# A change to a kernel

A Trainium2 kernel in raw Bass. Each change is traced through the code before it is run; then its result is given, and at the end why.

## The inputs

From the reference program:

~~~python
kernel_name = 'mk_gps_d2_gnn_r16_9e2c30'
~~~

The reference program's inputs, by name, type and shape:

~~~text
x: float32 [3125, 256]
src: int32 [100000]
dst: int32 [100000]
L0_gnn_Wq: float32 [2, 256, 256]
L0_gnn_Wk: float32 [2, 256, 256]
L0_gnn_Wv: float32 [2, 256, 256]
L0_gnn_Wo: float32 [2, 256, 256]
L0_gnn_ln_g: float32 [2, 256]
L0_gnn_ln_b: float32 [2, 256]
L0_gnn_w1: float32 [256, 1024]
L0_gnn_b1: float32 [1024]
L0_gnn_w2: float32 [1024, 256]
L0_gnn_b2: float32 [256]
L0_mix_w_qkv: float32 [768, 256, 5]
L0_mix_bn_gamma: float32 [768]
L0_mix_bn_beta: float32 [768]
L0_mix_w_dw: float32 [768, 1, 5]
L0_mix_w_pw: float32 [768, 32, 1]
L0_mix_w_res: float32 [256, 512, 1]
L0_mix_b_res: float32 [256]
L0_ffn_attention_mask: float32 [8, 1, 1, 256]
L0_ffn_wr: float32 [256, 1]
L0_ffn_br: float32 [1]
L0_ffn_w1: float32 [256, 1024]
L0_ffn_b1: float32 [1024]
L0_ffn_w2: float32 [1024, 256]
L0_ffn_b2: float32 [256]
L1_gnn_W: float32 [256, 256]
L1_mix_Wq: float32 [4, 256, 256]
L1_mix_Wk: float32 [4, 256, 256]
L1_mix_Wv: float32 [4, 256, 256]
L1_mix_Wo: float32 [4, 256, 256]
L1_mix_bo: float32 [4, 256]
L1_mix_ln1_g: float32 [4, 256]
L1_mix_ln1_b: float32 [4, 256]
L1_mix_W1: float32 [4, 256, 1024]
L1_mix_b1: float32 [4, 1024]
L1_mix_W2: float32 [4, 1024, 256]
L1_mix_b2: float32 [4, 256]
L1_mix_ln2_g: float32 [4, 256]
L1_mix_ln2_b: float32 [4, 256]
L1_ffn_W_gat: float32 [256, 16]
L1_ffn_att_src: float32 [4, 4]
L1_ffn_att_dst: float32 [4, 4]
L1_ffn_b_gat: float32 [16]
L1_ffn_ln_gamma: float32 [16]
L1_ffn_ln_beta: float32 [16]
L1_ffn_W1: float32 [4, 256, 512]
L1_ffn_b1: float32 [4, 512]
L1_ffn_W2: float32 [4, 512, 256]
L1_ffn_b2: float32 [4, 256]
L1_ffn_edge_index: int32 [2, 65536]
~~~

## The kernel

This version passes the check below. Parts that the changes do not touch are left out, as marked.

~~~python
from contextlib import ExitStack, contextmanager
import math
import numpy as np
import concourse.bass as bass
from concourse import mybir
F32 = mybir.dt.float32
I32 = mybir.dt.int32
BF16 = mybir.dt.bfloat16
ALU = mybir.AluOpType
ACT = mybir.ActivationFunctionType
AX = mybir.AxisListType.X
N, D, E = 3125, 256, 100000
P = 125
NT = N // P
ET = E // P
NV = 832
HEADS, DK = 8, 32
ROW = 2 * D
WIDE = HEADS * (DK + 1) + 1
GG = 4
GROUPS = NV // GG
BIG = 1.0e30
SLOTS = 4
TAIL = 112
EC = 65536 // 128
LOWS, HIGHS, WINDOWS, LAST = 64, 49, 25, 3135
TILES, CHUNKS, PAD = 544, 32, 4095 << 12
# ... lines 28 to 34 stand in the diff
ATANH_MAX = 0.5 * math.log((1.0 + MAXNORM) / (1.0 - MAXNORM))
class Names:
    pass
class Fetch:
    def __init__(self, nc, name):
        self.sem, self.due = nc.alloc_semaphore("fetched_" + name), 0
    def start(self, eng, pairs):
        for dst, dram in pairs:
# ... lines 43 to 46 left out
def fetching(*sets):
    def side(block, s):
        @block.sync
        def _(sp):
            for fetch, pairs in sets:
                fetch.start(sp, pairs)
    return side
def together(*sides):
    def side(block, s):
        for one in sides:
            one(block, s)
    return side
COUNT = [0]
@contextmanager
def phase(nc, g, *names):
    COUNT[0] += 1
    sems = [nc.alloc_semaphore(f"{n}_{COUNT[0]}") for n in names]
    with nc.Block() as block:
        yield block, dict(zip(names, sems))
    nc.clear_and_free_semaphores(sems)
    nc.all_engine_barrier()
# ... lines 68 to 74 left out
def before(eng, sem, t, unit=1, more=0, light=False):
# ... lines 76 to 80 left out
class Steps:
    def __init__(self, eng, sem, t=None, per=0):
        self.eng, self.sem, self.t, self.per, self.n = eng, sem, t, per, 0
    def __call__(self, ins):
        self.n += 1
        ins.then_inc(self.sem, 1)
        hold(self.eng, self.sem, self.n if self.t is None else self.t * self.per + self.n)
    def end(self):
        assert self.t is None or self.n == self.per, (self.n, self.per)
# ... lines 90 to 107 left out
    def sb(name, shape, dt=F32):
# ... lines 109 to 114 left out
    g.ident = sb("ident", [128, 128])
# ... lines 116 to 120 left out
    g.cat = sb("cat", [128, 2 * MIX + 64])
# ... lines 122 to 125 left out
    g.stat = sb("stat", [P, 8 * NT])
# ... lines 127 to 129 left out
    g.places = view(38400, E2 // 128).bitcast(I32)
# ... lines 131 to 137 left out
    g.h1 = sb("h1", [128, 2 * MIX])
# ... lines 139 to 141 left out
    g.ps = ctx.enter_context(nc.psum_tensor("ps", [128, 8, 512], F32))
# ... lines 143 to 145 left out
    g.mlp_w, g.proj_w, g.out_w, g.conv_w, g.small_a, g.small_b = (
        Fetch(nc, n) for n in ("mlp", "proj", "out", "conv", "small_a", "small_b"))
    g.h_back = [nc.alloc_semaphore(f"h_back{n}") for n in range(5)]
    g.proj = view(36608, 1536)
    return g
def constants(nc, g):
    with phase(nc, g, "made", "filled", "step") as (block, s):
# ... lines 153 to 159 left out
        def _(pool):
            nc.gpsimd.iota(it, [[1, 128]], base=0, channel_multiplier=0).then_inc(s["made"], 1)
            nc.gpsimd.iota(lane_i, [[1, 1]], base=0, channel_multiplier=1).then_inc(s["made"], 1)
            nc.gpsimd.memset(g.ident[:, :], 0.0).then_inc(s["made"], 1)
            nc.gpsimd.memset(g.ones[:, :], 1.0).then_inc(s["made"], 1)
            nc.gpsimd.memset(g.unit[:, :], 1.0).then_inc(s["made"], 1)
            nc.gpsimd.memset(g.eps[:, :], 1e-5).then_inc(s["made"], 1)
            nc.gpsimd.memset(g.ones_b, 1.0).then_inc(s["made"], 1)
            pool.wait_ge(s["made"], 7)
            nc.gpsimd.affine_select(out=g.ident[:, :], in_=g.ident[:, :], compare_op=ALU.not_equal, fill=1.0,
                                    base=0, pattern=[[-1, 128]], channel_multiplier=1).then_inc(s["filled"], 1)
        @block.vector
        def _(dve):
            V = nc.vector
            step = Steps(dve, s["step"])
            dve.wait_ge(s["made"], 7)
# ... lines 176 to 187 left out
def plan_visits(nc, g, src, dst, d, x, low, first_weights):
# ... lines 189 to 225 left out
    with phase(nc, g, "loaded", "iotas", "step", "key_ready", "key_stored", "key_back", "tau_ready", "gathered",
# ... lines 227 to 241 left out
        def _(sp):
# ... lines 243 to 258 left out
            sp.wait_ge(s["made"], 1)
# ... lines 260 to 283 left out
        def _(dve):
            step = Steps(dve, s["step"])
# ... lines 286 to 329 left out
            V.scalar_tensor_tensor(inn, df, 1.0, inn, ALU.add, ALU.mult).then_inc(s["made"], 1)
# ... lines 331 to 373 left out
def layernorm(nc, g, x, out, gamma=None, beta=None, side=None, counted=False):
    O3 = None if out is None else out.rearrange("p (t n) -> p t n", t=NT)
    mean, var, rstd, shift = (g.stat[:, k * NT:(k + 1) * NT] for k in range(4))
# ... lines 377 to 380 left out
    with phase(nc, g, "step", "counted", "var_ready", "std_ready", "ready", "scaled", "loaded", "side_a", "side_b") as (block, s):
# ... lines 382 to 385 left out
            def _(sp):
                sp.dma_start(g.o[:, 0:D], gamma.partition_broadcast(P)).then_inc(s["loaded"], 16)
                sp.dma_start(g.o[:, D:2 * D], beta.partition_broadcast(P)).then_inc(s["loaded"], 16)
        @block.vector
        def _(dve):
            step = Steps(dve, s["step"])
# ... lines 392 to 405 left out
            V.scalar_tensor_tensor(shift, mean, -1.0, rstd, ALU.mult, ALU.mult).then_inc(s["ready"], 1)
# ... lines 407 to 409 left out
            if gamma is not None:
                dve.wait_ge(s["loaded"], 32)
                for n in range(NT // 5):
                    five = O3[:, 5 * n:5 * n + 5, :]
# ... lines 414 to 423 left out
        def _(act):
# ... lines 425 to 429 left out
            with act.Fori(0, (NT - half) // 5) as i:
                for n in range(5):
                    t = i * 5 + (half + n)
                    nc.scalar.activation(col(out, t, D), col(x, t, D), ACT.Identity, bias=col(shift, t),
                                         scale=col(rstd, t)).then_inc(s["scaled"], 1)
# ... lines 435 to 440 left out
def tile_pass(nc, g, src, nk, outs, loads, finish, scale=None, shift=None, affine=None, hidden=None, bias=False, tables=None,
# ... lines 442 to 449 left out
    h1 = g.h1[:, 0:8 * P].rearrange("p (j r) -> p j r", r=P)
    def up(j):
# ... lines 452 to 494 left out
                act.sem_inc(s["taken"], 2)
# ... lines 496 to 609 left out
                split_bias(nc, g, Steps(dve, s["step"])).then_inc(s["bias"], 2)
# ... lines 611 to 615 left out
    V, (hi, rest, mid) = nc.vector, g.bias_parts
# ... lines 617 to 624 left out
def pair_pass(nc, g, src, H, func, finish, ready, scale=None, shift=None, affine=None, side=None, weave=None,
# ... lines 626 to 632 left out
    h1 = [g.h1[:, j * wide:(j + 1) * wide] if j < 6 else g.cat[:, 1024 + (j - 6) * wide:1024 + (j - 5) * wide] for j in range(nj)]
    def up(j):
# ... lines 635 to 645 left out
    with phase(nc, g, "staged", "turned", "fetched", "up", "act", "down", "kept", "side_a", "side_b", "step", "bias") as (block, s):
# ... lines 647 to 673 left out
        def _(pe):
            places = Places(weave.sum_pair if weave else None)
# ... lines 676 to 712 left out
        def _(dve):
            places = Places(weave.add_pair if weave else None)
# ... lines 715 to 728 left out
            split_bias(nc, g, Steps(dve, s["step"])).then_inc(s["bias"], 1)
# ... lines 730 to 741 left out
class Scatter:
    BATCH = 8
    def __init__(self, nc, rows, places, values):
        self.nc, self.rows, self.places, self.values = nc, rows.rearrange("(n o) -> n o", o=1), places, values
        self.landed = [nc.alloc_semaphore(f"placed{n}_{COUNT[0]}") for n in range(2)]
        self.given = self.base = 0
    def take(self, count):
        first, self.given = self.given, self.given + count
        assert self.given <= EC, self.given
        return first
    def send(self, pool, first, count):
        B = self.BATCH
        for c in range(first, first + count):
            n = c // B
            if c % B == 0 and n >= 2:
                pool.wait_ge(self.landed[n % 2], 16 * B * (n // 2))
            self.nc.gpsimd.indirect_dma_start(self.rows, bass.IndirectOffsetOnAxis(self.places[:, c - self.base:c - self.base + 1], 0),
                                              self.values[:, c - self.base:c - self.base + 1], None).then_inc(self.landed[n % 2], 16)
# ... lines 760 to 767 left out
            def _(sp):
                self.saved.start(sp, [(self.dram[:, n, :], ap[:, EC - TAIL:EC]) for n, ap in enumerate((self.places, self.values))])
        return side
    def bring_back(self, sp, at):
        self.base, self.places, self.values = EC - TAIL, at[:, 0:TAIL].bitcast(I32), at[:, TAIL:2 * TAIL].bitcast(I32)
        self.again.start(sp, [(ap, self.dram[:, n, :]) for n, ap in enumerate((self.places, self.values))])
    def beside(self, count):
        first = self.take(count)
        def side(block, s):
            @block.gpsimd
            def _(pool):
                self.send(pool, first, count)
        return side
# ... lines 781 to 788 left out
    def along(self, count, progress, marks):
        first = self.take(count)
        def side(block, s):
            @block.gpsimd
            def _(pool):
                self.send_along(pool, first, count, s[progress], marks)
        return side
# ... lines 796 to 806 left out
        self.marks = [g.view(at + (3 + n) * EC, EC) for n in range(2)]
# ... lines 808 to 810 left out
        self.count, self.first, self.through = (g.view(at + 128 + 64 * n, 64) for n in range(3))
# ... lines 812 to 819 left out
    def counted(self, V, sem, first=0, last=None):
# ... lines 821 to 830 left out
        first = self.first[:, 0:n]
# ... lines 832 to 913 left out
class RankByHigh(Ranking):
# ... lines 915 to 921 left out
            def _(sp):
                scatter.all_landed(sp)
                sp.dma_start(self.packed, d.by_low.rearrange("(p c) -> p c", p=128)).then_inc(s["loaded"], 16)
            @block.gpsimd
            def _(pool):
                self.triangle(pool, s["tri"])
            @block.vector
            def _(dve):
                V = nc.vector
                step = Steps(dve, s["step"])
                dve.wait_ge(s["loaded"], 16)
                step(V.tensor_scalar(high_i, self.packed, 18, None, ALU.logical_shift_right))
                step(V.tensor_copy(self.key, high_i))
# ... lines 935 to 948 left out
    def add_pair(self, t, place):
        V, q = self.nc.vector, 3 * t + place
# ... lines 951 to 955 left out
        n, places = q - 29, 44
# ... lines 957 to 969 left out
def add_into(ps, dst, coef, width=D):
# ... lines 971 to 975 left out
def split_k(dram, nk):
    return dram.rearrange("(k p) n -> p k n", k=nk)
def w3(buf, nk, n):
    return buf[:, 0:nk * n].rearrange("p (k n) -> p k n", k=nk)
def copy_into(ps, dst, rows=None):
# ... lines 981 to 1004 left out
def mix(nc, g, xn, x, w_qkv, gamma, beta, w_dw, w_pw, w_res, b_res, scatter, next_weights):
# ... lines 1006 to 1013 left out
        def _(act):
            nc.scalar.activation(g.b2, xn, ACT.Square).then_inc(s["squared"], 1)
            act.wait_ge(s["summed"], 1)
            nc.scalar.activation(nq, n2, ACT.Sqrt).then_inc(s["rooted"], 1)
            act.wait_ge(s["ready"], 1)
            nc.scalar.activation(za, n2, ACT.Ln, bias=1.0, scale=1.0)
            nc.scalar.activation(zb, n2, ACT.Ln, bias=1.0, scale=-1.0).then_inc(s["logged"], 1)
# ... lines 1021 to 1023 left out
            step = Steps(dve, s["step"])
# ... lines 1025 to 1029 left out
            V.tensor_scalar(n2, nq, MAXNORM, None, ALU.min).then_inc(s["ready"], 1)
# ... lines 1031 to 1042 left out
        def _(act):
            act.sem_inc(s["staged"], 1)
            with act.Fori(0, NT) as t:
                before(act, s["turned"], t)
                nc.scalar.activation(g.stage[:, 0:D], col(xn, t, D), ACT.Copy, scale=col(s1, t)).then_inc(s["staged"], 1)
# ... lines 1048 to 1050 left out
            pe.sem_inc(s["made"], 1)
# ... lines 1052 to 1066 left out
        def _(dve):
            dve.sem_inc(s["fetched"], 1)
            dve.sem_inc(s["kept"], 1)
            with dve.Fori(0, NT) as t:
                this(dve, s["turned"], t)
                before(dve, s["made"], t)
                nc.vector.tensor_copy(hT, psT).then_inc(s["fetched"], 1)
                this(dve, s["made"], t)
                nc.vector.tensor_copy(H3[:, 0:4, bass.ds(t * P, P)], psA)
                nc.vector.tensor_copy(H3[:, 4:6, bass.ds(t * P, P)], psB).then_inc(s["kept"], 1)
# ... lines 1077 to 1083 left out
        def _(sp):
            for a, b in ((gb, gamma), (bb, beta), (dw, w_dw[2])):
                sp.dma_start(a, b.rearrange("(j p) -> p j", p=128), allow_slow_non_contiguous=True).then_inc(s["loaded"], 16)
            sp.dma_start(brw, b_res.partition_broadcast(P)).then_inc(s["loaded"], 16)
            sp.dma_start(w3(g.w2, 4, D), split_k(w_res, 4)).then_inc(s["loaded"], 16)
            sp.wait_ge(s["zeroed"], 1)
            for q in range(4):
                sp.dma_start(BD[32 * q:32 * q + 32, :, 32 * q:32 * q + 32], w_pw[q]).then_inc(s["placed"], 16)
# ... lines 1092 to 1108 left out
            step = Steps(dve, s["step"])
# ... lines 1110 to 1121 left out
            V.tensor_tensor(sh, bb, sh, ALU.subtract).then_inc(s["ready"], 1)
# ... lines 1123 to 1126 left out
    with ExitStack() as ctx:
        small = g.cat[0:P, 2 * MIX:2 * MIX + 64]
        cat = [g.cat[0:P, 0:2 * MIX], g.h1[0:P, :]]
# ... lines 1130 to 1136 left out
        with phase(nc, g, "taken", "turned", "sq1", "nn1", "sq2", "nn2", "cat_ready", "sq3", "nn3", "out_ready",
# ... lines 1138 to 1182 left out
            def _(act):
                for q in (s["sq1"], s["nn1"], s["sq2"], s["nn2"], s["sq3"], s["nn3"], s["ofetched"], s["taken"]):
                    act.sem_inc(q, 1)
                def take(t, u):
                    two_before(act, s["turned"], t)
                    nc.scalar.copy(hjT[u], H3[:, :, bass.ds(t * P, P)]).then_inc(s["taken"], 1)
# ... lines 1189 to 1270 left out
        def _(act):
            nc.scalar.activation(sq, FT, ACT.Square).then_inc(s["squared"], 1)
            act.wait_ge(s["summed"], 1)
            nc.scalar.activation(nq, n2, ACT.Sqrt).then_inc(s["rooted"], 1)
            act.wait_ge(s["rooted"], 1)
            nc.scalar.activation(za, nq, ACT.Tanh).then_inc(s["tanhed"], 1)
# ... lines 1277 to 1279 left out
            step = Steps(dve, s["step"])
# ... lines 1281 to 1292 left out
        def _(dve):
            program(nc.vector, Steps(dve, s["step"]))
def graph_attention_layer(nc, g, d, Wo, gam, bet, upcoming, scatter, first):
    ps = [[g.ps[0:P, 2 + m + 3 * u, 0:D] for u in range(2)] for m in range(3)]
    wts = [g.w1[:, 0:512], g.w1[:, 512:1024], g.w1[:, 1024:1536]]
    rows = [g.h1[0:P, u * ROW:(u + 1) * ROW] for u in range(2)]
    rest = [g.o[:, u * D:(u + 1) * D] for u in range(2)]
    marks = {}
# ... lines 1301 to 1320 left out
        step = Steps(V, marks["cut"], t, 3)
# ... lines 1322 to 1330 left out
    tile_pass(nc, g, g.h, 2, [(mm_weights(wts[m], D), ps[m]) for m in range(3)], [], split, tables=[(d.kv, rows)], side=side,
              ready=[g.proj_w], also=keep_rows)
# ... lines 1333 to 1338 left out
        def _(sp):
            g.out_w.start(sp, [(w3(g.h1, 2, D), split_k(Wo, 2))])
            if first:
                scatter.bring_back(sp, g.w2)
            for n, back in enumerate(g.h_back):
                sp.dma_start(g.h[:, n * 5 * D:(n + 1) * 5 * D], d.h_kept[:, n * 5 * D:(n + 1) * 5 * D]).then_inc(back, 16)
            for fetch, pairs in upcoming:
                fetch.start(sp, pairs)
        if first:
            @block.scalar
            def _(act):
                act.wait_ge(s["counted"], 1)
                nc.scalar.activation(g.coef[:, 2 * NT:3 * NT], g.coef[:, NT:2 * NT], ACT.Sqrt).then_inc(s["rooted"], 1)
# ... lines 1352 to 1354 left out
            step = Steps(dve, s["step"])
# ... lines 1356 to 1368 left out
        def _(pool):
            nc.gpsimd.dma_start(g.x, d.x_kept).then_inc(s["side_b"], 16)
            pool.wait_ge(s["side_b"], 16)
    down = [g.ps[0:P, 4 + u, 0:D] for u in range(2)]
    add = add_into(down, g.h, g.unit)
# ... lines 1374 to 1381 left out
            def _(pool):
                scatter.again.wait(pool)
                scatter.send(pool, at, count)
# ... lines 1385 to 1388 left out
def edge_attention(nc, g, d):
# ... lines 1390 to 1404 left out
    cat = g.cat
# ... lines 1406 to 1409 left out
    spread = cat[0:HEADS, 1191:1227]
# ... lines 1411 to 1428 left out
    with phase(nc, g, "set", "chain", "one_hot", "picked", "multiplied", "reduced", "turned", "x_kept", "ended", "crossed",
# ... lines 1430 to 1435 left out
        def _(pool):
            for k in range(GROUPS):
                if k >= RG:
                    pool.wait_ge(s["weighed"], k - RG + 1)
                for j in range(GG):
                    v = k * GG + j
                    nc.gpsimd.indirect_dma_start(ring[k % RG][:, j, :], None, d.kv,
                                                 bass.IndirectOffsetOnAxis(g.srcv[:, v:v + 1], 0)).then_inc(got[k % RG], 16)
# ... lines 1444 to 1458 left out
        def _(dve):
# ... lines 1460 to 1489 left out
            def hot(k):
# ... lines 1491 to 1493 left out
                V.tensor_tensor(oh[k % 2].rearrange("p (j n) -> p j n", j=GG), g.iota[0:P, 0:P].unsqueeze(1).to_broadcast(wide),
                                g.relv[:, k * GG:(k + 1) * GG].unsqueeze(2).to_broadcast(wide), ALU.is_equal).then_inc(s["hot"], 1)
            def weigh(k):
# ... lines 1497 to 1501 left out
                V.tensor_tensor(heads(ms[k % 2])[:, :, :, 0:DK],
                                ring[k % RG][:, :, D:ROW].rearrange("p j (h c) -> p j h c", c=DK),
                                a.unsqueeze(3).to_broadcast([P, GG, HEADS, DK]), ALU.mult).then_inc(s["weighed"], 1)
            def local_ends(b):
# ... lines 1506 to 1510 left out
                V.tensor_tensor(ends, local[:, P - 1:P + 1].unsqueeze(2).to_broadcast([128, 2, VB]),
                                g.own_visit.unsqueeze(1).to_broadcast([128, 2, VB]), ALU.mult).then_inc(s["ended"], 1)
            def carry(b):
# ... lines 1514 to 1523 left out
                V.tensor_scalar(drops, g.ident[0:HEADS, 0:HEADS], drop, None, ALU.mult).then_inc(s["carried"], 1)
            def shift(b):
# ... lines 1526 to 1532 left out
                V.tensor_tensor(low, xT, top, ALU.subtract).then_inc(s["shifted"], 1)
            def rescale(b):
# ... lines 1535 to 1539 left out
                if b:
                    dve.wait_ge(s["zeroed"], b * VB)
                bank = flat[0:P, bass.ds(at[0], WIDE - 1)].rearrange("p (h c) -> p h c", c=DK + 1)
                V.tensor_tensor(bank, bank, factor.unsqueeze(2).to_broadcast([P, HEADS, DK + 1]), ALU.mult).then_inc(s["rescaled"], 1)
# ... lines 1544 to 1566 left out
        def _(pe):
# ... lines 1568 to 1586 left out
            def turn(b):
# ... lines 1588 to 1590 left out
                nc.tensor.transpose(psX, score[b % 2], g.ident[0:P, 0:P]).then_inc(s["turned"], 1)
# ... lines 1592 to 1594 left out
            def select(b):
                pe.wait_ge(s["carried"], b + 1)
                nc.tensor.matmul(psS, g.head_own, spread, start=True, stop=True).then_inc(s["selected"], 1)
            def turn_back(b):
                pe.wait_ge(s["shifted"], b + 1)
                nc.tensor.transpose(psA, low, g.ident[:, :]).then_inc(s["turned_back"], 1)
            def factor_row(b):
                pe.wait_ge(s["carried"], b + 1)
                pe.wait_ge(s["shifted"], b + 1)
                nc.tensor.matmul(psF, g.ones[0:HEADS, 0:P], drops, start=True, stop=True).then_inc(s["f_made"], 1)
            def add_up(k):
# ... lines 1606 to 1613 left out
                for j in range(GG):
                    if k * GG + j >= 2:
                        pe.wait_ge(s["zeroed"], k * GG + j - 1)
                    nc.tensor.matmul(flat[0:P, bass.ds(at[j], WIDE)], oh[k % 2][:, j * P:(j + 1) * P], ms[k % 2][:, j, :], start=False,
                                     stop=True, skip_group_check=True).then_inc(s["summed"], 1)
# ... lines 1619 to 1635 left out
        def _(act):
# ... lines 1637 to 1642 left out
            def factors(b):
# ... lines 1644 to 1647 left out
                nc.scalar.activation(factor, psF, ACT.Exp, scale=first_row).then_inc(s["factors"], 1)
            def weights(b):
# ... lines 1650 to 1652 left out
                nc.scalar.activation(weight, psA, ACT.Exp, scale=SCALE).then_inc(s["weights"], 1)
                if b >= 2:
                    act.wait_ge(s["z_kept"], SG * (b - 1))
                nc.scalar.activation(weight_z[b % 2], psA, ACT.Exp, scale=SCALE).then_inc(s["weights_z"], 1)
            def evict(k):
# ... lines 1658 to 1666 left out
                for j in range(GG):
# ... lines 1668 to 1670 left out
                    nc.scalar.copy(flat[0:P, bass.ds(clean[j], WIDE)], zeros[:, 0:WIDE]).then_inc(s["zeroed"], 1)
                    nc.scalar.copy(g.sums_all[:, bass.ds(home[j], WIDE)], flat[0:P, bass.ds(bank[j], WIDE)]).then_inc(s["evicted"], 1)
            def keep_z(k):
# ... lines 1674 to 1678 left out
                nc.scalar.copy(heads(ms[k % 2])[:, :, :, DK], a).then_inc(s["z_kept"], 1)
# ... lines 1680 to 1695 left out
def routed_ffn(nc, g, a, d, scatter):
    xn, x = g.h, g.x
    layernorm(nc, g, x, xn, side=together(scatter.beside(12), fetching(
        (g.mlp_w, big_weights(g, a["L0_ffn_w1"], a["L0_ffn_w2"])), (g.small_b, small_weights(g, a["L0_ffn_b1"], a["L0_ffn_b2"])))))
# ... lines 1700 to 1704 left out
    def take(n):
        at[0] += n
        return g.view(at[0] - n, n, P)
# ... lines 1708 to 1713 left out
    marks, through, zeros, tri = take(2 * NT), take(NT), take(NT), take(P)
    products, X3 = (b.rearrange("p (t n) -> p t n", t=NT) for b in (g.b2, xn))
    with phase(nc, g, "loaded", "step", "tri", "counted", "summed", "marked", "placed") as (block, s):
        @block.gpsimd
        def _(pool):
            nc.gpsimd.affine_select(out=tri, in_=g.ones[0:P, 0:P], compare_op=ALU.is_gt, fill=0.0, base=0, pattern=[[1, P]],
                                    channel_multiplier=-1).then_inc(s["tri"], 1)
        scatter.beside(40)(block, s)
        @block.sync
        def _(sp):
            sp.dma_start(wr, a["L0_ffn_wr"].rearrange("n o -> (n o)").partition_broadcast(P)).then_inc(s["loaded"], 16)
            sp.dma_start(br, a["L0_ffn_br"].partition_broadcast(P)).then_inc(s["loaded"], 16)
        @block.tensor
        def _(pe):
            for n in range(8):
                pe.wait_ge(s["counted"], n + 1)
                nc.tensor.matmul(g.ps[0:P, n % 2, 0:16], g.ones[0:P, 0:P], count, start=True, stop=True).then_inc(s["summed"], 1)
            pe.wait_ge(s["marked"], 1)
            pe.wait_ge(s["tri"], 1)
            nc.tensor.matmul(g.ps[0:P, 2, 0:2 * NT], g.ones[0:P, 0:P], marks, start=True, stop=True)
            nc.tensor.matmul(g.ps[0:P, 3, 0:NT], tri, marks[:, NT:2 * NT], start=True, stop=True).then_inc(s["placed"], 1)
        @block.vector
        def _(dve):
            V = nc.vector
            step = Steps(dve, s["step"])
# ... lines 1739 to 1754 left out
            def search(key, at, first, n0):
                step(V.memset(at, first))
                for n, size in enumerate((4096.0, 256.0, 16.0, 1.0)):
# ... lines 1758 to 1760 left out
                    V.tensor_reduce(count, cmp, AX, ALU.add).then_inc(s["counted"], 1)
# ... lines 1762 to 1771 left out
            V.tensor_scalar(marks[:, 0:NT], low, base[:, 1:2], None, ALU.is_gt)
            V.tensor_scalar(marks[:, NT:2 * NT], low, base[:, 1:2], None, ALU.is_equal).then_inc(s["marked"], 1)
            dve.wait_ge(s["placed"], 1)
            step(V.tensor_reduce(less, g.ps[0:P, 2, 0:NT], AX, ALU.add))
            step(V.tensor_copy(above, g.ps[0:P, 2, NT:2 * NT]))
            step(V.tensor_tensor_scan(through, above, zeros, 0.0, ALU.add, ALU.max))
            step(V.tensor_tensor(through, through, above, ALU.subtract))
            step(V.scalar_tensor_tensor(through, through, less, g.ps[0:P, 3, 0:NT], ALU.add, ALU.add))
            step(V.scalar_tensor_tensor(below, through, float(K1), marks[:, NT:2 * NT], ALU.is_lt, ALU.mult))
            step(V.tensor_tensor(below, below, marks[:, 0:NT], ALU.add))
# ... lines 1782 to 1788 stand in the diff
def mixer_out(g, a, l):
    return [(w3(g.cat[:, 1024:1536], 2, D), split_k(a["L1_mix_Wo"][l], 2))]
def mixer_small(g, a, l):
    return per_row(g, a["L1_mix_ln1_g"][l], a["L1_mix_ln1_b"][l]) + [(g.brow[:, :], a["L1_mix_bo"][l].partition_broadcast(3))]
def before_layer(g, a, l):
    return fetching((g.small_a, mixer_small(g, a, l)), (g.out_w, mixer_out(g, a, l)),
                    (g.mlp_w, big_weights(g, a["L1_mix_W1"][l], a["L1_mix_W2"][l])))
def graph_convolution(nc, g, a, d, scatter):
    layernorm(nc, g, g.x, g.h, side=together(scatter.beside(12), before_layer(g, a, 0)))
    ps = [g.ps[0:P, 4 + u, 0:D] for u in range(2)]
# ... lines 1799 to 1811 stand in the diff
        step = Steps(V, marks["cut"], t, 3)
        step(V.tensor_scalar(hi, ps[u], col(g.dinv, t), None, ALU.mult))
        step(V.scalar_tensor_tensor(rest[u], ps[u], col(g.dinv, t), hi, ALU.mult, ALU.subtract))
        step(V.tensor_copy(mid, rest[u]))
        step.end()
        return V.tensor_tensor(lo, rest[u], mid, ALU.subtract)
    tile_pass(nc, g, g.h, 2, [(mm_weights(g.cat, D), ps)], [], to_table, ready=[g.conv_w],
              tables=[(d.pieces, pieces)], side=side)
    return Convolution(nc, g, d, scatter)
class Convolution:
    RG = 3
    def __init__(self, nc, g, d, scatter):
        self.nc, self.g, self.d, self.scatter = nc, g, d, scatter
        self.acc = g.x
        W = 3 * D
        self.rows = [g.view(32000 + n * W // 2, W // 2, P).bitcast(BF16) for n in range(self.RG * GG)]
        self.oh = [g.cat[0:P, 256 * n:256 * n + 250].bitcast(BF16) for n in range(2)]
        self.bank = [g.ps[0:P, 6 + n, :] for n in range(2)]
# ... lines 1830 to 1834 left out
        def _(dve):
            self.nc.vector.memset(self.acc, 0.0)
            self.one_hots(0)
            self.one_hots(1)
    def one_hots(self, k):
        g, wide = self.g, [P, GG, P]
        self.nc.vector.tensor_tensor(self.oh[k % 2].rearrange("p (j n) -> p j n", j=GG),
                                     g.iota[0:P, 0:P].unsqueeze(1).to_broadcast(wide),
                                     g.relv[:, k * GG:(k + 1) * GG].unsqueeze(2).to_broadcast(wide), ALU.is_equal).then_inc(self.hot, 1)
    def beside(self, pairs, places=0, last=False, behind=0):
# ... lines 1845 to 1847 left out
        first, end = self.fetched, max(self.fetched, min(GROUPS, self.planned // 2 + self.RG - behind))
# ... lines 1849 to 1871 left out
    def woven(self, each, more=()):
        pairs = (NT + 1) // 2 if each == 0 else each * NT
        return Woven(self, self.planned - pairs - len(more), each, more)
# ... lines 1875 to 1879 left out
            def _(sp):
                self.scatter.all_landed(sp)
            @block.vector
            def _(dve):
                V = nc.vector
                step = Steps(dve, s["step"])
                A3 = self.acc.rearrange("p (t n) -> p t n", t=NT)
                dve.wait_ge(self.added, NV)
                step(V.tensor_tensor(A3, A3, g.dinv[:, :].unsqueeze(2).to_broadcast([P, NT, D]), ALU.mult))
                step(V.tensor_tensor(self.acc, self.acc, y, ALU.add))
                dve.wait_ge(self.back, 16)
                step(V.tensor_tensor(g.x, self.acc, old, ALU.add))
# ... lines 1892 to 1895 left out
        self.conv, self.each, self.more = conv, each, more
# ... lines 1897 to 1927 left out
        _, home = nc.values_load_multi_w_load_instructions(
            g.act_steer[:, k * 2 * GG + GG + 2 * (q % 2):k * 2 * GG + GG + 2 * (q % 2) + 2], engines=[dve.engine], min_val=0,
            max_val=(NT - 1) * D, skip_runtime_bounds_check_because="a window clamped below NT, times 256")
# ... lines 1931 to 1937 left out
            c.one_hots(k + 2)
def linear_attention(nc, g, a, d, l, conv):
    y = g.h
    q, k, v = g.b2, g.b3, g.b4
    side = conv.beside(0, places=2, behind=2 if l else 0)
    layernorm(nc, g, y, None, side=together(side, before_layer(g, a, l)) if l else side, counted=l > 0)
    ps = [[g.ps[0:P, 2 + 2 * u + m // 2, (m % 2) * D:(m % 2 + 1) * D] for u in range(2)] for m in range(3)]
# ... lines 1945 to 2019 stand in the diff
                                     skip_group_check=True)
                    nc.tensor.matmul(g.ps[:, 4 + c, 0:128], g.ones[0:P, :], kt, start=False, stop=False, skip_group_check=True)
            for c in range(2):
                nc.tensor.matmul(g.ps[:, 2 + c, 0:128], z, z, start=False, stop=True, skip_group_check=True)
                ins = nc.tensor.matmul(g.ps[:, 4 + c, 0:128], z, z, start=False, stop=True, skip_group_check=True)
            ins.then_inc(s["made"], 1)
            pe.wait_ge(s["ready"], 1)
            g.out_w.wait(pe)
            for c in range(2):
                ins = nc.tensor.matmul(g.ps[:, c, 0:D], ctxT[:, c, :], wo[:, c * D:(c + 1) * D], start=True, stop=True)
            ins.then_inc(s["fused"], 1)
        @block.vector
# ... lines 2032 to 2050 stand in the diff
def transformer(nc, g, a, d, conv):
    y = g.h
    for l in range(4):
        linear_attention(nc, g, a, d, l, conv)
        layernorm(nc, g, y, None, side=together(conv.beside(0, places=2, behind=2), fetching(
            (g.small_b, small_weights(g, a["L1_mix_b1"][l], a["L1_mix_b2"][l]) + per_row(g, a["L1_mix_ln2_g"][l], a["L1_mix_ln2_b"][l])))),
                  counted=True)
        upcoming = (g.proj_w, mixer_proj(g, a, l + 1)) if l < 3 else (
            g.conv_w, [(w3(g.cat[:, 1536:1568], 2, 16), split_k(a["L1_ffn_W_gat"], 2))])
        side = together(conv.beside(2 * NT + len(MORE), places=INMLP, last=l == 3, behind=2 if l < 3 else 0), fetching(upcoming))
        mlp(nc, g, y, 1024, ACT.Gelu, y, g.unit, ready=[g.mlp_w, g.small_b], affine=(g.vec[:, 32:34], g.vec[:, 34:36]),
            scale=g.stat[:, 2 * NT:3 * NT], shift=g.stat[:, 3 * NT:4 * NT], side=side,
            weave=conv.woven(2, MORE), stats=y if l < 3 else None)
# ... lines 2064 to 2074 left out
        self.rows = g.view(25760, TILES * 24).rearrange("p (t c) -> p t c", c=24)
# ... lines 2076 to 2101 left out
            def _(pool):
                nc.gpsimd.memset(seq_i[0:HEADS4, 0:1], 0)
                nc.gpsimd.memset(blk[:, 512:640], PAD).then_inc(s["blank"], 1)
# ... lines 2105 to 2126 left out
                step = Steps(dve, s["step"])
# ... lines 2128 to 2173 left out
class Lookup:
# ... lines 2175 to 2181 left out
        self.bank = [g.ps[:, 6 + n, 0:self.B * HEADS4] for n in range(2)]
# ... lines 2183 to 2205 left out
    def beside(self, e, stores):
# ... lines 2207 to 2221 left out
                def _(sp):
                    while self.fed < self.feeds_of(e):
                        self.feed(sp)
# ... lines 2225 to 2239 left out
        V, q = self.nc.vector, self.place["DVE"]
# ... lines 2241 to 2252 left out
        pe, first = nc.tensor, 2 * (q - self.LAG)
# ... lines 2254 to 2261 left out
        _, at = nc.values_load_multi_w_load_instructions(
            self.edges.at_look[:, first:first + 2], engines=[pe.engine], min_val=0, max_val=(WINDOWS - 1) * HEADS4,
            skip_runtime_bounds_check_because="a window clamped below WINDOWS, times 4")
# ... lines 2265 to 2274 left out
def edge_weights(nc, g, look):
# ... lines 2276 to 2284 left out
    ends, init, rows = g.ht[:, 0:2], g.ht[:, 4:5], g.h1[0:1, 0:512]
    psR, psC = g.ps[0:1, 6, 0:256], g.ps[:, 7, 0:1]
    with phase(nc, g, "ordered", "turned", "step", "put", "rowed", "carried", "turned_back") as (block, s):
# ... lines 2288 to 2290 left out
            step = Steps(dve, s["step"])
# ... lines 2292 to 2320 left out
        def _(pe):
# ... lines 2322 to 2325 left out
            for n in range(2):
                pe.wait_ge(s["put"], n + 1)
                nc.tensor.transpose(psR[:, 0:128], ends[:, 0:1], g.ident[:, :])
                nc.tensor.transpose(psR[:, 128:256], ends[:, 1:2], g.ident[:, :]).then_inc(s["rowed"], 1)
# ... lines 2330 to 2333 left out
    with phase(nc, g, "turned", "step", "shifted", "expd") as (block, s):
        @block.tensor
        def _(pe):
            for k in range(CS):
                ins = nc.tensor.transpose(flat[:, k * 128:(k + 1) * 128], own[:, k * 128:(k + 1) * 128], g.ident[:, :])
            ins.then_inc(s["turned"], 1)
        @block.vector
        def _(dve):
            V = nc.vector
            step = Steps(dve, s["step"])
# ... lines 2344 to 2355 left out
            V.tensor_tensor(t3, z, t3, ALU.subtract).then_inc(s["shifted"], 1)
# ... lines 2357 to 2363 left out
        def _(act):
            act.wait_ge(s["shifted"], 1)
            nc.scalar.activation(E.rows[:, :, 16:20], fwd.rearrange("p (t h) -> p t h", h=HEADS4), ACT.Exp).then_inc(s["expd"], 1)
            act.wait_ge(s["expd"], 1)
# ... lines 2368 to 2380 left out
        def _(act):
            for k in range(NC):
                rows = E.rows[:, k * CH:(k + 1) * CH, :]
                if k >= 2:
                    act.wait_ge(s["summed"], k - 1)
                nc.scalar.copy(pieces[k % 2][:, :, 0, :], rows).then_inc(s["high"], 1)
                act.wait_ge(s["rest"], k + 1)
                nc.scalar.copy(pieces[k % 2][:, :, 1, :], rows).then_inc(s["mid"], 1)
# ... lines 2389 to 2449 left out
        both = work[:, 200:400]
# ... lines 2451 to 2454 left out
            step = Steps(dve, s["step"])
# ... lines 2456 to 2476 left out
        def _(act):
            act.wait_ge(s["shifted"], 1)
            nc.scalar.activation(both, both, ACT.Exp).then_inc(s["expd"], 1)
            act.wait_ge(s["expd"], 1)
    return mine
def experts(nc, g, a, d, out):
    H, EX = HEADS4, EX4
# ... lines 2484 to 2494 left out
    layernorm(nc, g, x, xn, side=weights_of(0))
# ... lines 2496 to 2499 left out
    ps = [g.ps[0:P, 4 + u, 0:16] for u in range(2)]
# ... lines 2501 to 2504 left out
        def _(pool):
            nc.gpsimd.dma_start(d.x_kept, x).then_inc(s["side_b"], 16)
            pool.wait_ge(s["side_b"], 16)
# ... lines 2508 to 2532 left out
            step = Steps(dve, s["step"])
# ... lines 2534 to 2553 left out
    for e in range(EX):
        beside = together(weights_of(e + 1), look.beside(e, homes[e] is None)) if e + 1 < EX else look.beside(e, False)
# ... lines 2556 to 2566 left out
    def take(n):
        at[0] += n
        return g.view(at[0] - n, n, P)
# ... lines 2570 to 2575 left out
        def _(sp):
            for n, b in enumerate((a["L1_ffn_b_gat"], a["L1_ffn_ln_gamma"], a["L1_ffn_ln_beta"])):
                sp.dma_start(par[:, 16 * n:16 * n + 16], b.partition_broadcast(P)).then_inc(s["loaded"], 16)
        @block.gpsimd
        def _(pool):
            nc.gpsimd.memset(lower, 0.0).then_inc(s["lowset"], 1)
            pool.wait_ge(s["lowset"], 1)
            for n in range(1, EX):
                nc.gpsimd.memset(lower[:, n * EX:n * EX + n], 1.0).then_inc(s["lowset"], 1)
        @block.scalar
        def _(act):
            act.wait_ge(s["var"], 1)
            nc.scalar.activation(q1, v1, ACT.Sqrt, bias=g.eps[0:P, :], scale=1.0 / 16).then_inc(s["std"], 1)
            act.wait_ge(s["shifted"], 1)
            nc.scalar.activation(ex, scr, ACT.Exp).then_inc(s["expd"], 1)
# ... lines 2591 to 2593 left out
            step = Steps(dve, s["step"])
# ... lines 2595 to 2642 left out
        def _(sp):
            for n in range(NT // TS):
                sp.wait_ge(s["mixed"], EX * TS * (n + 1))
                sp.dma_start(out[n * TS * P:(n + 1) * TS * P, :].rearrange("(t p) n -> p t n", p=P),
                             total[:, n * TS * D:(n + 1) * TS * D].rearrange("p (t n) -> p t n", t=TS)).then_inc(s["written"], 16)
            sp.wait_ge(s["written"], 16 * (NT // TS))
# ... lines 2649 to 2663 left out
    def dram(name, shape, dt=F32):
        return nc.dram_tensor(name, shape, dt, kind="Internal").ap()
# ... lines 2666 to 2681 left out
        layernorm(nc, g, g.x, g.h, side=together(by_low.beside(12), by_low.keep_tail(d.tail)))
# ... lines 2683 to 2692 left out
        mlp(nc, g, g.h, 1024, ACT.Relu, g.x, g.unit, ready=[g.mlp_w, g.small_b], weave=rank)
# ... lines 2694 to 2728 left out
~~~

## The check

Each version is built for the chip and then run in the instruction-level simulator with its race detector on. The run must end, and the outputs must be finite and agree with the reference within bounds. A version can fail by a data race, a semaphore race, a deadlock, NaN or inf, wrong values, a read of memory that it has not written, or a refusal by the build. The simulator fills memory that was never written with NaN and refuses most reads of bytes that still belong to an earlier tile.

## Change 1, to the kernel above

~~~diff
--- before.py
+++ after.py
@@ -28,7 +28,7 @@
 FILLED = 537
 HEADS4, EX4 = 4, 4
 MORE = tuple(t for t in range(NT) if t % 3 != 1)[:16]
-INQKV, SOFT, CTX, INOUT, INMLP = 9, 18, 18, 10, 18
+INQKV, SOFT, INOUT, INMLP = 9, 24, 10, 20
 MIX = 768
 E2 = 65536
 MAXNORM = float(np.float32(1.0) - np.float32(1e-5))
@@ -1782,7 +1782,7 @@
             step(V.tensor_tensor(g.coef[:, 0:NT], below, wt, ALU.mult))
             step(V.tensor_tensor(x, x, xn, ALU.add))
     mlp(nc, g, xn, 1024, ACT.Gelu_apprx_tanh, x, g.coef[:, 0:NT], ready=[g.mlp_w, g.small_b],
-        side=together(scatter.along(130, "up", range(0, 4 * (NT + 1) // 2)), fetching((g.conv_w, [(w3(g.cat[:, 0:512], 2, D), split_k(a["L1_gnn_W"], 2))]),
+        side=together(scatter.along(140, "up", range(0, 4 * (NT + 1) // 2)), fetching((g.conv_w, [(w3(g.cat[:, 0:512], 2, D), split_k(a["L1_gnn_W"], 2))]),
                                                     (g.proj_w, mixer_proj(g, a, 0)))))
 def mixer_proj(g, a, l):
     return proj_weights(g.proj, [a["L1_mix_" + w][l] for w in ("Wq", "Wk", "Wv")])
@@ -1799,13 +1799,13 @@
     pieces = [g.o[:, u * 384:(u + 1) * 384].bitcast(BF16) for u in range(2)]
     rest = [g.h1[0:P, u * D:(u + 1) * D] for u in range(2)]
     marks = {}
-    first = scatter.take(10)
+    first = scatter.take(40)
     def side(block, s):
         marks["cut"] = s["side_a"]
         @block.gpsimd
         def _(pool):
             nc.gpsimd.dma_start(d.x_kept, g.x).then_inc(s["side_b"], 16)
-            scatter.send(pool, first, 10)
+            scatter.send(pool, first, 40)
             pool.wait_ge(s["side_b"], 16)
     def to_table(V, t, u):
         hi, mid, lo = (pieces[u][:, n * D:(n + 1) * D] for n in range(3))
@@ -1945,75 +1945,56 @@
     wts = [g.proj[:, 512 * n:512 * (n + 1)] for n in range(3)]
     aff = (g.vec[:, 32:34], g.vec[:, 34:36])
     both = g.view(12800, 2 * NT * D, P).rearrange("p (m t n) -> p m t n", m=2, t=NT)
+    kcol, marks = g.o[:, 0:D], {}
     def keep(V, t, u):
+        fresh = couple[u][:, 1, :]
+        if t:
+            V.wait_ge(marks["peak"], t)
+            V.tensor_tensor(kcol, kcol, fresh, ALU.max).then_inc(marks["peak"], 1)
+        else:
+            V.tensor_copy(kcol, fresh).then_inc(marks["peak"], 1)
         return V.tensor_copy(col(v, t, D), ps[2][u])
+    def peaks(block, s):
+        marks["peak"] = s["side_a"]
     def keep_both(S, t, u):
         return S.copy(both[:, :, t, :], couple[u])
     couple = [g.ps[0:P, 2 + 2 * u, 0:2 * D].rearrange("p (m n) -> p m n", m=2) for u in range(2)]
     two = g.proj[:, 0:1024].rearrange("p (m k n) -> p k m n", m=2, k=2)
     tile_pass(nc, g, y, 2, [(lambda c: two[:, c], couple), (mm_weights(wts[2], D), ps[2])], [], keep, affine=aff,
-              scale=g.stat[:, 2 * NT:3 * NT], shift=g.stat[:, 3 * NT:4 * NT], side=conv.beside(NT, places=INQKV, behind=2), weave=conv.woven(1),
+              scale=g.stat[:, 2 * NT:3 * NT], shift=g.stat[:, 3 * NT:4 * NT], side=together(peaks, conv.beside(NT, places=INQKV, behind=2)), weave=conv.woven(1),
               ready=[g.proj_w, g.small_a], also=keep_both)
     S = float(DK) ** -0.25
     Q4 = q.rearrange("p (n d) -> p n d", d=DK)
     K3 = k.rearrange("p (t n) -> p t n", t=NT)
-    KT = k.rearrange("p (t n) -> p n t", t=NT)
     qm = g.ht[0:P, 0:NT * HEADS]
-    kcol = g.o[:, 0:D]
     kmT = g.vec[:, 0:2]
     bd = g.h1[:, 0:256].rearrange("p (k n) -> p k n", k=2)
-    with phase(nc, g, "step", "kcol", "kturn", "kmax", "krow", "ksub", "qsub", "kexp", "qexp") as (block, s):
+    ctxT = g.h1[:, 640:896].rearrange("p (c n) -> p c n", c=2)
+    rk = g.h1[:, 256:512].rearrange("p (c n) -> p c n", c=2)
+    wctx, wo = g.proj[:, 0:512], g.cat[:, 1024:1536]
+    hd = g.h1[:, 512:640]
+    FIVES = NT // 5
+    halves = ((0, 13), (13, NT))
+    with phase(nc, g, "kturn", "kmax", "krow", "ksub", "kexp", "qsub", "qexp", "zeroed", "masked", "step", "made", "ready",
+               "fused") as (block, s):
         conv.beside(0, places=SOFT)(block, s)
-        @block.vector
-        def _(dve):
-            V = nc.vector
-            step = Steps(dve, s["step"])
-            V.tensor_reduce(kcol, KT, AX, ALU.max).then_inc(s["kcol"], 1)
-            step(V.tensor_reduce(qm, Q4, AX, ALU.max))
-            V.tensor_tensor(Q4, Q4, qm.unsqueeze(2).to_broadcast([P, NT * HEADS, DK]), ALU.subtract).then_inc(s["qsub"], 1)
-            dve.wait_ge(s["kturn"], 1)
-            step(V.tensor_reduce(kmT, g.ps[:, 0, 0:2 * P].rearrange("p (k r) -> p k r", r=P), AX, ALU.max))
-            for c in range(2):
-                ins = V.tensor_scalar(bd[:, c, :], g.ident[:, :], kmT[:, c:c + 1], None, ALU.mult)
-            ins.then_inc(s["kmax"], 1)
-            dve.wait_ge(s["krow"], 1)
-            step(V.tensor_copy(kcol, g.ps[0:P, 1, 0:D]))
-            V.tensor_tensor(K3, K3, kcol.unsqueeze(1).to_broadcast([P, NT, D]), ALU.subtract).then_inc(s["ksub"], 1)
-            dve.wait_ge(s["qexp"], 1)
-            step(V.tensor_reduce(qm, Q4, AX, ALU.add))
-            step(V.reciprocal(qm, qm))
-            step(V.tensor_tensor(Q4, Q4, qm.unsqueeze(2).to_broadcast([P, NT * HEADS, DK]), ALU.mult))
         @block.tensor
         def _(pe):
-            pe.wait_ge(s["kcol"], 1)
             for c in range(2):
                 ins = nc.tensor.transpose(g.ps[:, 0, c * P:(c + 1) * P], kcol[:, c * 128:(c + 1) * 128], g.ident[0:P, 0:P])
             ins.then_inc(s["kturn"], 1)
+            pe.wait_ge(s["zeroed"], 1)
+            z = g.o[0:1, 256:384]
+            for c in range(2):
+                nc.tensor.matmul(g.ps[:, 2 + c, 0:128], z, z, start=True, stop=False, skip_group_check=True)
+                nc.tensor.matmul(g.ps[:, 4 + c, 0:128], z, z, start=True, stop=False, skip_group_check=True)
             pe.wait_ge(s["kmax"], 1)
             for c in range(2):
                 ins = nc.tensor.matmul(g.ps[0:P, 1, c * 128:(c + 1) * 128], g.ones[:, 0:P], bd[:, c, :], start=True, stop=True)
             ins.then_inc(s["krow"], 1)
-        @block.scalar
-        def _(act):
-            act.wait_ge(s["qsub"], 1)
-            nc.scalar.activation(q, q, ACT.Exp, scale=S).then_inc(s["qexp"], 1)
-            act.wait_ge(s["ksub"], 1)
-            nc.scalar.activation(k, k, ACT.Exp, scale=S).then_inc(s["kexp"], 1)
-            act.wait_ge(s["kexp"], 1)
-    ctxT = g.h1[:, 0:256].rearrange("p (c n) -> p c n", c=2)
-    rk = g.h1[:, 256:512].rearrange("p (c n) -> p c n", c=2)
-    wctx, wo = g.proj[:, 0:512], g.cat[:, 1024:1536]
-    hd = g.h1[:, 512:640]
-    with phase(nc, g, "masked", "zeroed", "made", "step", "ready", "fused") as (block, s):
-        conv.beside(0, places=CTX)(block, s)
-        @block.tensor
-        def _(pe):
-            pe.wait_ge(s["zeroed"], 1)
-            z = g.o[0:1, 0:128]
-            for c in range(2):
-                nc.tensor.matmul(g.ps[:, 2 + c, 0:128], z, z, start=True, stop=False, skip_group_check=True)
-                nc.tensor.matmul(g.ps[:, 4 + c, 0:128], z, z, start=True, stop=False, skip_group_check=True)
             for t in range(NT):
+                if t % 5 == 0:
+                    pe.wait_ge(s["kexp"], t // 5 + 1)
                 for c in range(2):
                     kt = k[:, t * D + c * 128:t * D + (c + 1) * 128]
                     nc.tensor.matmul(g.ps[:, 2 + c, 0:128], v[:, t * D + c * 128:t * D + (c + 1) * 128], kt, start=False, stop=False,
@@ -2032,19 +2013,55 @@
         def _(dve):
             V = nc.vector
             step = Steps(dve, s["step"])
-            V.memset(g.o[0:1, 0:128], 0.0).then_inc(s["zeroed"], 1)
+            V.memset(g.o[0:1, 256:384], 0.0).then_inc(s["zeroed"], 1)
             V.memset(hd, 0.0).then_inc(s["masked"], 1)
+            dve.wait_ge(s["kturn"], 1)
+            step(V.tensor_reduce(kmT, g.ps[:, 0, 0:2 * P].rearrange("p (k r) -> p k r", r=P), AX, ALU.max))
+            for c in range(2):
+                ins = V.tensor_scalar(bd[:, c, :], g.ident[:, :], kmT[:, c:c + 1], None, ALU.mult)
+            ins.then_inc(s["kmax"], 1)
             dve.wait_ge(s["masked"], 1)
             for b in range(4):
                 V.memset(hd[32 * b:32 * b + 32, 32 * b:32 * b + 32], 1.0).then_inc(s["masked"], 1)
+            dve.wait_ge(s["krow"], 1)
+            for n in range(FIVES):
+                five = K3[:, 5 * n:5 * n + 5, :]
+                V.tensor_tensor(five, five, g.ps[0:P, 1, 0:D].unsqueeze(1).to_broadcast([P, 5, D]), ALU.subtract).then_inc(s["ksub"], 1)
+            def rows(a, b):
+                return Q4[:, a * HEADS:b * HEADS, :], qm[:, a * HEADS:b * HEADS]
+            def spread(m):
+                return m.unsqueeze(2).to_broadcast([P, m.shape[1], DK])
+            step(V.tensor_reduce(qm, Q4, AX, ALU.max))
+            for a, b in halves:
+                some, m = rows(a, b)
+                V.tensor_tensor(some, some, spread(m), ALU.subtract).then_inc(s["qsub"], 1)
+            dve.wait_ge(s["qsub"], 2)
+            for n, (a, b) in enumerate(halves):
+                some, m = rows(a, b)
+                dve.wait_ge(s["qexp"], n + 1)
+                step(V.tensor_reduce(m, some, AX, ALU.add))
+                step(V.reciprocal(m, m))
+                V.tensor_tensor(some, some, spread(m), ALU.mult)
             dve.wait_ge(s["masked"], 5)
             dve.wait_ge(s["made"], 1)
             step(V.reciprocal(rk, g.ps[:, 4:6, 0:128]))
             for c in range(2):
-                step(V.tensor_tensor(rk[:, c, :], rk[:, c, :], hd, ALU.mult))
+                ins = V.tensor_tensor(rk[:, c, :], rk[:, c, :], hd, ALU.mult)
+            step(ins)
             V.tensor_tensor(ctxT, g.ps[:, 2:4, 0:128], rk, ALU.mult).then_inc(s["ready"], 1)
             dve.wait_ge(s["fused"], 1)
             step(V.tensor_copy(wctx.rearrange("p (c n) -> p c n", c=2), g.ps[:, 0:2, 0:D]))
+        @block.scalar
+        def _(act):
+            for n in range(FIVES):
+                act.wait_ge(s["ksub"], n + 1)
+                five = k[:, 5 * n * D:5 * (n + 1) * D]
+                nc.scalar.activation(five, five, ACT.Exp, scale=S).then_inc(s["kexp"], 1)
+            for n, (a, b) in enumerate(halves):
+                act.wait_ge(s["qsub"], n + 1)
+                some = q[:, a * D:b * D]
+                nc.scalar.activation(some, some, ACT.Exp, scale=S).then_inc(s["qexp"], 1)
+            act.wait_ge(s["qexp"], 2)
     down = [g.ps[0:P, 4 + u, 0:D] for u in range(2)]
     tile_pass(nc, g, q, 2, [(mm_weights(wctx, D), down)], [], add_into(down, y, g.unit), bias=True, side=conv.beside((NT + 1) // 2, places=INOUT, behind=2),
               weave=conv.woven(0), ready=[g.small_a], stats=y)
~~~

### Trace

1. The diff in order.
 - Constants: `SOFT` 18 to 24, `CTX` dropped, `INMLP` 18 to 20.
 - `scatter.along(130` becomes 140; `take(10)`/`send(..., 10)` becomes 40.
 - `keep` gains a running maximum into `kcol = g.o[:, 0:D]`, counted on `marks["peak"] = s["side_a"]`, reading `couple[u][:, 1, :]` (banks 2 and 4, columns 256:512).
 - The softmax phase and the context phase become one. The k softmax is split into five blocks, the q softmax into two halves. `ctxT` moves to `g.h1[:, 640:896]`, the zero row to `g.o[0:1, 256:384]`.
 - The final `rk` products share one step, and ACT ends on `act.wait_ge(s["qexp"], 2)`.

2. Scatter counts. `take` asserts `self.given <= EC`, with EC = 65536 // 128 = 512. Does the new sum still place every chunk?
 - Before: 12 + 40 + 130 + 12 + 10 = 204. Each layer gave 2 + 9 + 18 + 18 + 10 + 2 + 18 = 77, so four gave 308. Total 512.
 - After: 12 + 40 + 140 + 12 + 40 = 244. Each layer gives 2 + 9 + 24 + 10 + 2 + 20 = 67, so four give 268. Total 512.
 The assertion holds and nothing is left unplaced. The sends still wait on `landed[n % 2]` every eighth chunk from n = 2. `CTX` is used only in the deleted `conv.beside` line among those printed.

3. The 40 sends in graph convolution sit on Pool between the `d.x_kept` DMA and `pool.wait_ge(s["side_b"], 16)`. The wait still stands behind them, so g.x is saved before that block ends. The sends need no semaphore from that phase; they only run longer.

4. Running maximum.
 - At t = 0, `V.tensor_copy(kcol, fresh)` makes peak 1. At t = 1, `V.wait_ge(marks["peak"], 1)` precedes the read of kcol. At t = 12 the wait is 12, and at t = 24 it is 24, with a final value of 25.
 - The same-engine read after write, which the Trainium skill (VectorE page) says needs a semaphore, is therefore guarded.
 - kcol is written before any read, so no NaN enters. `tensor_tensor` has one SBUF and one PSUM input, which is legal.
 - `if t:` needs a Python integer; `both[:, :, t, :]` indexes with plain t, so unrolled Python is consistent. The loop itself is left out.

5. Who else touches the couple bank? `keep_both` on ACT copies `couple[u]`, all 512 columns of bank 2 + 2u. Formerly DVE read only `ps[2][u]`, bank 3 + 2u. Now DVE and ACT can both read bank 2 (or 4) in the same tile. The bytes are only read by both, so no value race exists. The Trainium skill (PSUM page) says colliding reads of one bank × quadrant by ScalarE and VectorE raise an error on silicon. Whether the hidden `tile_pass` orders `also` against `finish`, and whether the detector counts two reads, is not printed. This stays as a risk.

6. Does PE overwrite couple[u] while DVE still reads it? `keep` returns the v copy, issued after the max on the strict-FIFO DVE queue, so the completion that releases u covers the max. PE issues the couple matmuls before the `ps[2]` matmuls in the output list and completes in order, so a wait on the v matmul covers k as well. The exact wait lines are left out.

7. First part of the merged phase. PE transposes kcol into bank 0; kcol was finished in the previous phase, which ends with `all_engine_barrier`. The zero memset takes columns 256:384 of g.o, disjoint from kcol 0:256, so there is no conflict with the transposes. PE waits zeroed 1, then zero-starts banks 2–5, each with its own `start=True`. DVE waits kturn, reduces bank 0 under a step and makes bd; PE waits kmax and writes bank 1.

8. k blocks. DVE waits krow and subtracts bank 1 from tiles 0–4, ..., 20–24, giving ksub 1..5. ACT waits n + 1 and writes kexp 1..5. PE at t = 0, 5, 20 waits 1, 2, 5. `K3[:, 5n:5n+5]` and `k[:, 5nD:5(n+1)D]` name the same bytes. Bank 1 is next written by the fused matmuls after `ready`, which DVE increments after all five subtracts, so bank 1 is safe.

9. q halves. Halves are tiles 0–12 and 13–24; `Q4[:, a*8:b*8]` equals `q[:, a*D:b*D]`.
 - qm is reduced under a step, then two subtracts give qsub 1 and 2. DVE waits 2 before any `m` is rewritten, which closes the write-after-read.
 - ACT exps half 0 after qsub 1 while DVE works in half 1: disjoint.
 - DVE waits qexp n + 1, then the sum and reciprocal follow under steps, and the product behind them. The last product has no increment, but later DVE steps complete behind it.

10. Deadlock? DVE reaches qexp only after issuing all ksub; ACT does the five k exps and then the q exps; PE needs only kexp, then `made`. DVE waits made after the q work, PE waits ready, DVE waits fused. No cycle appears.

11. Buffers in h1: bd 0:256, rk 256:512, hd 512:640, ctxT 640:896, all disjoint within 1536 columns. hd: masked 1 before the four block memsets, 5 before use. `step(ins)` waits the second rk product; the first completes earlier in FIFO. `wctx` in g.proj is rewritten only after the fused matmuls.

12. A removed wait: `act.wait_ge(s["kexp"], 1)` ended ACT's part of the old softmax phase; now PE waits kexp 5. Numerically, the maximum is of the same PSUM k values, and the shift is unchanged.

13. Weighing. Every printed order closes. The riskiest new access is DVE's read of `couple[u][:, 1, :]` beside the ACT copy of the same bank: a possible bank conflict, though both are reads, and the hidden schedule decides. The running maximum itself is closed by `V.wait_ge(marks["peak"], t)`. The forecast is a pass, with a bank conflict as the main alternative.

Verdict before the run: it passes the check (chance of passing: 72 in 100).

### Result

The version failed with a data race.

~~~text
PsumBankConflict: PSUM bank conflict (core 0): Activation READ(ps) and the earlier DVE READ(ps) both use PSUM bank 2, partitions 0-31, and nothing orders them: the earlier instruction is DVE instruction #6275 and engine Activation is only synchronized with DVE instructions through #6272.
Prior Instruction I-128985 : DVE TensorCopy wait:S[down_27]>=2 out=[dt.float32@o_set:[[768, 125], [1, 256]]] in=[dt.float32@ps_set+1280:[[4096, 125], [1, 256]]]  update:S[side_a_27]++1
Current Instruction I-128423 : ACT TensorCopy wait:S[down_27]>=2 out=[dt.float32@arena_set+12800:[[39104, 125], [6400, 2], [1, 256]]] in=[dt.float32@ps_set+1024:[[4096, 125], [1, 512]]]  update:S[taken_27]++1
~~~

## Trying a fix

Step 5 found this as a risk. The prior read at `ps_set+1280` is `V.tensor_copy(kcol, fresh)`; the current one at `ps_set+1024` is `keep_both`. Both wait only for `down_27>=2`. ACT must wait for this tile's `peak` increment, so that the DVE read ends first.

~~~diff
--- before.py
+++ after.py
@@ -1958,4 +1958,5 @@
         marks["peak"] = s["side_a"]
     def keep_both(S, t, u):
+        S.wait_ge(marks["peak"], t + 1)
         return S.copy(both[:, :, t, :], couple[u])
     couple = [g.ps[0:P, 2 + 2 * u, 0:2 * D].rearrange("p (m n) -> p m n", m=2) for u in range(2)]
~~~

ACT reads bank 2 or 4 only after the increment of tile t's copy or maximum. DVE raises the count to t + 2 only after waiting for t + 1, so the extra waiter brings no semaphore race. The v copy uses bank 3 or 5. The risk is a deadlock, if the left-out DVE order asks for later ACT work before `keep`, or a fault in the merged phase that this message hid. A pass is more likely. Chance of passing: 73 in 100.

The patched version passed the check.

The run confirms that ordering ACT's copy behind DVE's read through `peak` clears the check, and that neither the feared deadlock nor a fault in the merged phase appears; the patched version was not run on a chip. The patch cures the fault. It gives up the overlap of the two reads of one tile, which sharing a bank forbids anyway, and keeps the running maximum and the merged phase. No printed line needs the same mend.

## Why change 1 failed

The deciding rule is in the message and on the Trainium skill's PSUM page: two engines on one bank and quadrant at once collide, two reads included. Before the change DVE read only `ps[2][u]`, in bank 3 or 5, apart from ACT's `couple[u]`.

A chip is exposed too (not run): where the reads overlap in time, the page gives `PSUM_COLLISION` and mostly wrong data.

The trace in hindsight. Step 5 reached the pair and the banks, then left the matter open. It said "The bytes are only read by both, so no value race exists" and doubted "whether the detector counts two reads". The same step cited the PSUM page, which counts reads against reads, and the result reports such a bank conflict as a data race. It also allowed for an order between `also` and `finish`. The printed lines gave no reason for one: before the change the two callbacks read separate banks, and the only wait added to `keep` was on `marks["peak"]`, which no printed ACT line touched.

Step 13 said "Every printed order closes", though no printed wait ordered DVE and ACT on that bank. It then called the conflict merely possible, "though both are reads", left it to the hidden schedule, and forecast a pass.

Step 4 checked the operand's legality and kcol's chain, not the bank. The recounts in steps 2 and 4 hold: 244 + 4 × 67 = 512, and a final peak of 25.

To carry over. When a change makes one engine access a PSUM bank that another engine also uses, compare the quadrants and look for waits that order the two accesses, directly or through a third engine; two reads collide as well, at the same or at different bytes, and a semaphore one engine uses on itself does not order the other.
